# A change to a kernel

A Trainium2 kernel in raw Bass. Each change is traced through the code before it is run; then its result is given, and at the end why.

## The inputs

The reference program's inputs, by name, type and shape:

~~~text
L0_attn_x: float32 [8, 256, 128]
L0_attn_Wq: float32 [128, 128]
L0_attn_bq: float32 [128]
L0_attn_Wk: float32 [128, 128]
L0_attn_bk: float32 [128]
L0_attn_Wv: float32 [128, 128]
L0_attn_bv: float32 [128]
L0_attn_Wo: float32 [128, 128]
L0_attn_bo: float32 [128]
L0_ffn_wg: float32 [64, 128]
L0_ffn_shared_w1: float32 [768, 128]
L0_ffn_shared_w2: float32 [128, 384]
L0_ffn_expert_w1: float32 [64, 768, 128]
L0_ffn_expert_w2: float32 [64, 128, 384]
L1_attn_Wq: float32 [4, 128, 128]
L1_attn_bq: float32 [4, 128]
L1_attn_Wk: float32 [4, 128, 128]
L1_attn_bk: float32 [4, 128]
L1_attn_Wv: float32 [4, 128, 128]
L1_attn_bv: float32 [4, 128]
L1_attn_Wo: float32 [4, 128, 128]
L1_attn_bo: float32 [4, 128]
L1_attn_W1: float32 [4, 128, 512]
L1_attn_b1: float32 [4, 512]
L1_attn_W2: float32 [4, 512, 128]
L1_attn_b2: float32 [4, 128]
L1_attn_ln1_s: float32 [4, 128]
L1_attn_ln1_b: float32 [4, 128]
L1_attn_ln2_s: float32 [4, 128]
L1_attn_ln2_b: float32 [4, 128]
L1_attn_lnf_s: float32 [128]
L1_attn_lnf_b: float32 [128]
L1_ffn_w_router: float32 [128]
L1_ffn_w_block: float32 [128, 128]
~~~

## The kernel

This version passes the check below. Parts that the changes do not touch are left out, as marked.

~~~python
from contextlib import ExitStack
import numpy as np
import concourse.bass as bass
from concourse import mybir
ALU = mybir.AluOpType
ACT = mybir.ActivationFunctionType
AX = mybir.AxisListType
F32 = mybir.dt.float32
F16 = mybir.dt.float16
I32 = mybir.dt.int32
U32 = mybir.dt.uint32
P = 128
D = 128
BATCH, SEQ = 8, 256
TOK = BATCH * SEQ
TILES = TOK // P
GT = 4
GROUP = GT * P
GROUPS = TOK // GROUP
HEADS, DH = 16, 8
# ... lines 21 to 26 left out
LAYERS, FF = 4, 512
FFB = FF // P
# ... lines 29 to 42 left out
C_BEFORE = C_PE + 2 * D
# ... lines 44 to 73 left out
        self.eng, self.sem, self.n, self.off = eng, sem, 0, 0
# ... lines 75 to 87 left out
def program(nc, cst, xt0, xr0, l0w, l0p, l0r, bo0, l0s, ew, l1w, l1p, l1r, fin_r, mod_w, out):
    with ExitStack() as ctx:
# ... lines 90 to 92 left out
        def sem(name):
            if name not in sems:
                sems[name] = ctx.enter_context(nc.semaphore(name))
            return sems[name]
# ... lines 97 to 99 left out
        C = sb("consts", [C_ALL])
# ... lines 101 to 125 left out
        A = carve([("xt", (TOK,), F32), ("w", (4 * P,), F32), ("z", (2, GT, 2 * D), F32), ("kp", (2, GT, D), F32),
# ... lines 127 to 139 left out
        NORMS = {"first": (0, 0), "combine": (0, GROUPS), "final": (0, 2 * GROUPS),
                 "norm1": (1, 0), "second": (1, GROUPS * LAYERS), "norm2": (2, 0), "last": (2, GROUPS * LAYERS)}
# ... lines 142 to 147 left out
        rstd = sb("rstd", [6, GT])
# ... lines 149 to 173 left out
        B = carve([("h", (GROUPS, GT, D), F32), ("ht", (GROUPS, GROUP), F32), ("q", (GROUPS, GROUP), F32),
                   ("z", (GROUPS, GT * Z), F32), ("kp", (GROUPS, GT, D), F32), ("eq", (2, GROUP), F32),
# ... lines 176 to 178 left out
        late = [B["kp"][:, m] for m in range(GROUPS)] + [B["eq"][:, m] for m in range(2)]
        late = [(a if len(a.shape) == 2 else a.rearrange("p i d -> p (i d)")) for a in late]
        layer_cols = sb("layer_cols", [LAYERS, LP])
        bq_up = sb("bq_up", [LAYERS])
# ... lines 183 to 199 left out
        def tiles(buf, g):
            return buf[:, GT * g:GT * (g + 1)]
# ... lines 202 to 205 left out
        def norm_stats(v, ch, kind, n, g, src, shifted=False):
            s = 2 * NORMS[kind][0] + g % 2
            for i in range(GT):
                k = ch.did(v.bn_stats(stats[:, s, i, :], src[:, i, :]))
            ch.after(k)
            v.sem_inc(sem("steps"))
            for i in range(GT):
                k = ch.did(v.bn_aggr(mv[:, s, i, :], stats[:, s, i, :]))
            ch.after(k)
            if shifted or kind in ("first", "second", "last"):
                v.tensor_scalar(neg_mean[:, s, :], mv[:, s, :, 0], -1.0, None, ALU.mult)
            v.tensor_scalar(veps[:, s, :], mv[:, s, :, 1], EPS_LN, None, ALU.add).then_inc(
                sem(f"var{NORMS[kind][0]}_ready"), 1)
        def norm_rstd(pool, kind, n, g):
            which, before = NORMS[kind]
            s = 2 * which + g % 2
            pool.wait_ge(sem(f"var{which}_ready"), before + n + 1)
            pool.tensor_tensor(rstd[:, s, :], veps[:, s, :], minus_half[:], ALU.pow).then_inc(
                sem(f"rstd{which}_ready"), 1)
        def norm_shift(pool, kind, n, g):
            which, before = NORMS[kind]
            s = 2 * which + g % 2
# ... lines 228 to 245 stand in the diff
        LAG = 2
        FIRST, REST = range(0, 3), range(3, RB)
        def tiles_at(buf, g):
            return buf[:, bass.ds(g * GT, GT), :]
        flat_ring = ring[:].rearrange("p j n -> p (j n)")
        w_qkv, w_o = flat_ring[:, 0:3 * P], flat_ring[:, 3 * P:4 * P]
        w_up, w_down = flat_ring[:, 4 * P:8 * P], flat_ring[:, 8 * P:12 * P]
        at = LW
        lrows = flat_ring[:, at:at + 4 * LAYERS * D].rearrange("p (l n) -> p l n", l=LAYERS)
        at += 4 * LAYERS * D
        mod_sb, fin_rows = flat_ring[:, at:at + 2 * D], flat_ring[:, at + 2 * D:at + 4 * D]
        at += 4 * D
        scores = flat_ring[:, at:at + 2 * GROUP].rearrange("p (s n) -> p s n", s=2)
        at += 2 * GROUP
        at_spare = at
        spare = [hidden[:].rearrange("p a n -> p (a n)")[:, TOPK * D * k:TOPK * D * (k + 1)] for k in range(4)]
        spare += [flat_ring[:, at + TOPK * D * k:at + TOPK * D * (k + 1)] for k in range(4)]
        spare += [arena[:, at_relu + TOPK * D * k:at_relu + TOPK * D * (k + 1)] for k in range(6)]
        spare += [gates[:].rearrange("p i e -> p (i e)"), logits[:].rearrange("p i e -> p (i e)")]
        def returned_in(i):
            experts = 16 * NE // RING
            if i < 2:
# ... lines 268 to 279 left out
        x2, state, plus = x1, shared, x1t[:].rearrange("p (i d) -> p i d", d=D)
        ITEMS = GROUPS * LAYERS
        def pipeline(eng, fill, slot, tail, body=None):
            fill()
            with eng.Fori(1, LAYERS) as l:
# ... lines 285 to 290 left out
            slot(ITEMS - 1, ITEMS - 1, 1)
            tail()
        def item(k, back):
            return 0 <= k - back < ITEMS
# ... lines 295 to 322 left out
        def key_value_parts(g, odd, t):
            out = A["kvp"][:, g % 2, t, :].rearrange("p (e o h d) -> p o e h d", o=2, h=HEADS, d=DH)[:, odd]
            kp = A["kp"][:, g % 2, t, :].rearrange("p (h d) -> p h d", d=DH)
            val = A["z"][:, g % 2, t, D:2 * D].rearrange("p (e o h) -> p o e h", o=2, h=HEADS)[:, odd]
            return (out, kp.unsqueeze(1).to_broadcast([P, DH // 2, HEADS, DH]),
# ... lines 328 to 334 left out
        def _(sp):
# ... lines 336 to 353 left out
            for g in range(GROUPS):
                sp.wait_ge(sem("x1_ready"), g + 1)
                sp.dma_start(rows[:, GT * g:GT * g + GT, 0:D], tiles(x1, g)).then_inc(sem("rows_out"), 16)
                if g:
                    sp.wait_ge(sem("gates_ready"), g)
                    sp.dma_start(rows[:, GT * (g - 1):GT * g, D:ROUTED], tiles(gates, g - 1)).then_inc(sem("rows_out"), 16)
            sp.wait_ge(sem("gates_ready"), GROUPS)
            sp.dma_start(rows[:, GT * (GROUPS - 1):, D:ROUTED], tiles(gates, GROUPS - 1)).then_inc(sem("rows_out"), 16)
# ... lines 362 to 364 left out
            sp.wait_ge(sem("rows_mm"), NE + LAG - 1)
            sp.dma_start(w_qkv, l1w[0][:, 0:3 * P]).then_inc(sem("second_xt_then_qkv_in"), 16)
            sp.dma_start(layer_cols[:], l1p).then_inc(sem("cols_in"), 16)
            sp.dma_start(lrows, l1r.rearrange("l a d -> l (a d)").partition_broadcast(P)).then_inc(sem("rows_in"), 16)
            sp.dma_start(w_o, l1w[0][:, 3 * P:4 * P]).then_inc(sem("wo_then_o_in"), 16)
            mine = returned_dram.rearrange("(i p k) d -> i p (k d)", p=P, k=TOPK)
            for u in range(BACK):
                sp.wait_ge(sem(f"scattered{u}"), 16 * RB * len(range(u, NEG, BACK)))
            for i in range(TILES):
                sp.dma_start(spare[i], mine[i]).then_inc(returned_in(i)[0], 16)
            sp.dma_start(w_up, l1w[0][:, 4 * P:8 * P]).then_inc(sem("xt_then_up_in"), 16)
            sp.dma_start(w_down, l1w[0][:, 8 * P:12 * P]).then_inc(sem("sw_then_down_in"), 16)
            sp.dma_start(mod_sb, mod_w).then_inc(sem("l0p_then_mod_in"), 16)
            sp.dma_start(fin_rows, fin_r.rearrange("a d -> (a d)").partition_broadcast(P)).then_inc(sem("xr_then_fin_in"), 16)
            with sp.Fori(1, LAYERS) as l:
                w = l1w[bass.ds(l, 1)].rearrange("a p n -> (a p) n")
                sp.wait_ge(sem("kv1_mm"), 2 * GROUPS * l)
                sp.dma_start(w_qkv, w[:, 0:3 * P]).then_inc(sem("second_xt_then_qkv_in"), 16)
                sp.wait_ge(sem("out1_mm"), GROUPS * l)
                sp.dma_start(w_o, w[:, 3 * P:4 * P]).then_inc(sem("wo_then_o_in"), 16)
                sp.wait_ge(sem("up_mm"), FFB * GROUPS * l)
                sp.dma_start(w_up, w[:, 4 * P:8 * P]).then_inc(sem("xt_then_up_in"), 16)
                sp.wait_ge(sem("down_mm"), GROUPS * l)
# ... lines 388 to 393 stand in the diff
        def _(pe):
            cum, ones = C[:, C_CUM:C_CUM + P], C[:, C_ONES:C_ONES + P]
            tile_of = lambda t: slice(P * t, P * t + P)
            def project_first(g):
                if g == 1:
                    pe.wait_ge(sem("second_xt_then_qkv_in"), 16)
                if g == 2:
                    pe.wait_ge(sem("xt_then_up_in"), 16)
                if g:
                    pe.wait_ge(sem("q_parts"), g)
                if g >= 2:
                    pe.wait_ge(sem("rden_ready"), g - 1)
                if g >= 3:
                    pe.wait_ge(sem("logits_ready"), g - 2)
                pe.matmul(bank[0][:], w0[:, W_Q:W_Q + P], cols(xt, g), start=True, stop=True).then_inc(sem("q_mm_then_score_mm"), 1)
                for h in range(2):
                    if g:
                        pe.wait_ge(sem("z0_ready"), 2 * (g - 1) + h + 1)
                    if g >= 2 and h == 0:
                        pe.wait_ge(sem("inv_den_ready"), g - 1)
                    if g >= 3 and h == 1:
                        pe.wait_ge(sem("x1t_ready"), g - 2)
# ... lines 416 to 420 left out
            def sum_keys(g):
# ... lines 422 to 425 left out
                for t in range(GT):
                    if t % 2:
                        pe.matmul(to[:, tile_of(t)], A["kp"][:, g % 2, t - 1, :], ones, start=True, stop=False)
                    mm = pe.matmul(to[:, tile_of(t)], A["kp"][:, g % 2, t, :], cum, start=(t % 2 == 0), stop=True)
# ... lines 430 to 442 left out
            def first_state(g):
# ... lines 444 to 447 left out
                for b in range(2):
                    mm = pe.matmul(bank[1][:, P * b:P * b + P], A["kp"][:, g % 2, 2 * b, :],
# ... lines 450 to 536 left out
            def shared_hidden(g, f):
# ... lines 538 to 549 left out
                up, plain = hidden_banks(m)
                pe.matmul(bank[up][:], sw1[:, P * (FB + f):P * (FB + f) + P], cols(x1t, g), start=True, stop=True)
# ... lines 552 to 671 left out
            for n in range(NE):
                Q, j = n // EG, n % EG
                if n >= LAG:
                    done = expert_result(n - LAG)
                if j == 0 and Q >= 2:
                    done = turn_results(Q - 2, 1)
                elif j in (1, 2) and Q < NEG - 1:
                    done = turn_inputs(Q + 1, j - 1)
                elif j == 3 and Q >= 1:
                    done = turn_results(Q - 1, 0)
                if n:
                    done.then_inc(sem("rows_mm"), 1)
# ... lines 684 to 722 left out
            def turn(src, b, done):
                for t in range(GT):
                    mm = pe.transpose(bank[b][:, P * t:P * t + P], src[:, t, :], ident)
                mm.then_inc(sem(done), 1)
# ... lines 727 to 751 left out
            def sum_kv(n, k, g):
# ... lines 753 to 755 left out
                elif k >= 2:
                    pe.wait_ge(sem("x_ready"), n + 2 if k < ITEMS - 1 else ITEMS + 1)
                for t in range(GT):
                    mm = pe.matmul(bank[5][:, (D + 1) * (t // 2):(D + 1) * (t // 2 + 1)], B["kp"][:, g, t, :],
# ... lines 760 to 762 left out
                pe.wait_ge(sem("kvm_ready"), n + 1)
                if k >= 2:
                    pe.wait_ge(sem("relu_ready"), FFB * (n - 1))
                for t in range(GT):
                    mm = pe.matmul(bank[6 + t // 2][:, (D + HEADS) * (t % 2):(D + HEADS) * (t % 2 + 1)],
                                   B["q"][:, g, P * t:P * t + P], kvm(g)[:, t // 2, :], start=True, stop=True)
                mm.then_inc(sem("num_mm"), 1)
            def turn_attention(n, k, g):
                pe.wait_ge(sem("an1_ready"), n + 1)
                if k >= 1:
                    pe.wait_ge(sem("at_ready"), n)
                turn(B["h"][:, g], 1, "turned2")
            def output(n, k, g, l):
                pe.wait_ge(sem("wo_then_o_in"), 16 * (l + 2))
                pe.wait_ge(sem("at_ready"), n + 1)
                if k < 2:
                    pe.wait_ge(sem("q1_ready"), n + 1)
                elif k < ITEMS - 1:
                    pe.wait_ge(sem("q1_ready"), n + 2)
                else:
                    pe.wait_ge(sem("mid_ready"), n)
                for t in range(GT):
                    mm = pe.matmul(bank[2][:, P * t:P * t + P], B["ht"][:, g, P * t:P * t + P], w_o,
# ... lines 786 to 792 stand in the diff
                    pe.wait_ge(sem("ht_ready"), n + 3)
                else:
                    pe.wait_ge(sem("h2t_ready"), n)
                turn(B["h"][:, g], 0, "turned3")
            def up(n, k, g, l):
                pe.wait_ge(sem("xt_then_up_in"), 16 * (l + 2))
                pe.wait_ge(sem("h2t_ready"), n + 1)
                for f in range(FFB):
                    if k >= ITEMS - 2 and (f < 2 or k == ITEMS - 1):
                        pe.wait_ge(sem("relu_ready"), FFB * (n - 1) + f + 1)
                    elif f == 0:
                        pe.wait_ge(sem("z_ready"), 2 * (n + (3 if k else 2)))
                    elif f == 2:
                        pe.wait_ge(sem("an1_ready"), n + 2)
                    pe.matmul(bank[(3, 4, 6, 7)[f]][:], w_up[:, P * f:P * f + P], B["ht"][:, g], start=True,
                              stop=True).then_inc(sem("up_mm"), 1)
            def down(n, k, g, l):
                pe.wait_ge(sem("sw_then_down_in"), 16 * (l + 2))
                pe.wait_ge(sem("relu_ready"), FFB * (n + 1))
                if k < ITEMS - 2:
                    pe.wait_ge(sem("kvm_ready"), n + 3)
                else:
                    pe.wait_ge(sem("x_ready"), GROUPS + n)
                for t in range(GT):
                    for f in range(FFB):
                        mm = pe.matmul(bank[5][:, P * t:P * t + P],
                                       B["relu"][:, g % 2, f, P * t:P * t + P], w_down[:, P * f:P * f + P],
                                       start=(f == 0), stop=(f == FFB - 1))
                mm.then_inc(sem("down_mm"), 1)
            def turn_x3(g):
# ... lines 823 to 825 left out
                else:
                    pe.wait_ge(sem("at_ready"), ITEMS)
                turn(state[:, GT * g:GT * g + GT], 1, "turned_x3")
            def score(g):
                if g == 0:
                    pe.wait_ge(sem("l0p_then_mod_in"), 48)
                    pe.wait_ge(sem("mid_ready"), ITEMS)
# ... lines 833 to 842 left out
            def transform(g):
                if g:
                    pe.wait_ge(sem("gelu_ready"), g)
                else:
                    pe.wait_ge(sem("h2t_ready"), ITEMS)
                for t in range(GT):
                    mm = pe.matmul(bank[0][:, P * t:P * t + P], B["ht"][:, g, P * t:P * t + P], mod_sb[:, P:2 * P],
                                   start=True, stop=True)
                mm.then_inc(sem("block_mm"), 1)
            def slot(t, k, l):
                g = k % GROUPS
                sum_kv(t - 1, k - 1, (g - 1) % GROUPS)
                turn_norm1(t, k, g)
                attend(t - 1, k - 1, (g - 1) % GROUPS)
                project(t, k, g, layer_of(l, k, 0))
                turn_attention(t - 1, k - 1, (g - 1) % GROUPS)
                turn_norm2(t - 2, k - 2, (g - 2) % GROUPS)
                down(t - 3, k - 3, (g - 3) % GROUPS, layer_of(l, k, 3))
                output(t - 1, k - 1, (g - 1) % GROUPS, layer_of(l, k, 1))
                up(t - 2, k - 2, (g - 2) % GROUPS, layer_of(l, k, 2))
            def tail():
                last, g = ITEMS - 1, GROUPS - 1
                sum_kv(last, last, g)
                attend(last, last, g)
                down(last - 2, last - 2, g - 2, LAYERS - 1)
                turn_attention(last, last, g)
# ... lines 869 to 881 stand in the diff
                    score(f)
                    transform(f)
                    own_scores(f)
                turn_x3(3)
                score(3)
                own_scores(3)
                transform(3)
            def sum_rows(i, b, t):
                landed, count = returned_in(i)
                pe.wait_ge(landed, count)
                for k in range(TOPK):
                    mm = pe.matmul(bank[b][:, tile_of(t)], ident, spare[i][:, D * k:D * k + D], start=(k == 0),
                                   stop=(k == TOPK - 1))
                mm.then_inc(sem("rows_summed"), 1)
            def fill():
                sum_rows(3, 0, 3)
                sum_rows(GT + 2, 6, 2)
                sum_rows(GT + 3, 6, 3)
                sum_rows(2 * GT, 1, 0)
                sum_rows(2 * GT + 1, 1, 1)
                turn_norm1(0, 0, 0)
                project(0, 0, 0, 0)
# ... lines 904 to 913 left out
                turn_norm2(0, 0, 0)
# ... lines 915 to 918 left out
                up(0, 0, 0, 0)
# ... lines 920 to 925 left out
        def _(act):
# ... lines 927 to 952 left out
            def keep_logits(g):
                act.wait_ge(sem("logits_mm"), g + 1)
                act.activation(tiles(logits, g), bank3(0, NE), ACT.Copy).then_inc(sem("logits_ready"), 1)
            def exp_gates(g):
# ... lines 957 to 961 left out
                act.activation(tiles(best_exp, g), tiles(best_exp, g), ACT.Exp).then_inc(sem("best_exp_ready"), 1)
# ... lines 963 to 985 left out
            for g in range(GROUPS):
# ... lines 987 to 989 left out
                if g:
                    norm_apply_scalar(act, "first", g - 1, g - 1, A["xs"], tiles(x1, g - 1), "x1_ready")
# ... lines 992 to 1012 left out
            norm_apply_scalar(act, "first", GROUPS - 1, GROUPS - 1, A["xs"], tiles(x1, GROUPS - 1), "x1_ready")
# ... lines 1014 to 1068 left out
            def norm2_columns(n, g, l):
                act.wait_ge(sem("turned3"), n + 1)
                act.sem_inc(sem("steps"))
                act.activation(B["ht"][:, g], bank[0][:], ACT.Identity, bias=layer_col(l, 4),
                               scale=layer_col(l, 3)).then_inc(sem("h2t_ready"), 1)
            def relus(n, g, l, which=range(FFB)):
                for f in which:
                    act.wait_ge(sem("up_mm"), FFB * n + f + 1)
                    act.sem_inc(sem("steps"))
                    act.activation(B["relu"][:, g % 2, f], bank[(3, 4, 6, 7)[f]][:], ACT.Relu,
                                   bias=layer_col(l, 5 + f)).then_inc(sem("relu_ready"), 1)
            def apply_second(g):
                norm_apply_scalar(act, "second", g, g, B["h"][:, g], tiles(state, g), "x3_ready")
            def keep_x3t(g):
                act.wait_ge(sem("turned_x3"), g + 1)
                act.activation(B["ht"][:, g], bank[1][:], ACT.Copy).then_inc(sem("x3t_ready"), 1)
# ... lines 1085 to 1091 left out
                act.activation(own_s[:, GT * g:GT * g + GT], bank3(1)[:, :, 0], ACT.Copy).then_inc(sem("own_ready"), 1)
            def gelu(g):
                act.wait_ge(sem("block_mm"), g + 1)
                act.activation(B["q"][:, g].rearrange("p (i d) -> p i d", d=D), bank3(0),
                               ACT.Gelu_apprx_tanh).then_inc(sem("gelu_ready"), 1)
            def twice(g):
                act.activation(B["kp"][:, g], tiles(state, g), ACT.Copy, scale=2.0).then_inc(sem("twice_ready"), 1)
            def slot(t, k, l):
                g = k % GROUPS
                if item(k, 0):
                    norm1_columns(t, g, layer_of(l, k, 0))
                    exp_q(t, k, g, layer_of(l, k, 0))
                if item(k, 1):
                    attention_columns(t - 1, (g - 1) % GROUPS)
                if item(k, 2):
                    norm2_columns(t - 2, (g - 2) % GROUPS, layer_of(l, k, 2))
                if item(k, 0):
                    exp_k(t, k, g)
                if item(k, 2):
                    relus(t - 2, (g - 2) % GROUPS, layer_of(l, k, 2))
            def tail():
                last, g = ITEMS - 1, GROUPS - 1
# ... lines 1114 to 1130 stand in the diff
                twice(1)
                keep_x3t(2)
                apply_second(3)
                keep_scores(2)
                gelu(2)
                keep_own(2)
                twice(2)
                keep_x3t(3)
                keep_scores(3)
# ... lines 1140 to 1147 stand in the diff
                norm_apply_scalar(act, "norm1", g, g, tiles(state, g), B["h"][:, g], "h1_ready")
            def fill():
                act.activation(B["ek"][:, 0, 0, 0:1], minus_one[:], ACT.Exp)
                norm1_columns(0, 0, 0)
                exp_q(0, 0, 0, 0)
                begin_x(1)
                exp_k(0, 0, 0)
                apply_norm1(1)
                attention_columns(0, 0)
                norm1_columns(1, 1, 0)
                begin_x(2)
                exp_q(1, 1, 1, 0)
                exp_k(1, 1, 1)
                norm2_columns(0, 0, 0)
                apply_norm1(2)
                relus(0, 0, 0, (0, 1))
                begin_x(3)
                relus(0, 0, 0, (2, 3))
                attention_columns(1, 1)
                norm1_columns(2, 2, 0)
                exp_q(2, 2, 2, 0)
                exp_k(2, 2, 2)
# ... lines 1170 to 1173 left out
        def _(pool):
# ... lines 1175 to 1185 left out
            def key_values(g, odd, which):
                for t in which:
                    pool.tensor_tensor(*key_value_parts(g, odd, t), ALU.mult).then_inc(sem("kvp_ready"), 1)
            def add_bias(g):
# ... lines 1190 to 1192 left out
                pool.tensor_tensor(tiles(xr, g), tiles(xr, g), bo_bc[:].unsqueeze(1).to_broadcast([P, GT, D]),
# ... lines 1194 to 1197 left out
            for g in range(GROUPS):
                if g:
                    norm_rstd(pool, "first", g - 1, g - 1)
# ... lines 1201 to 1208 left out
            norm_rstd(pool, "first", GROUPS - 1, GROUPS - 1)
# ... lines 1210 to 1251 left out
            def add_bo(n, g, l):
                pool.wait_ge(sem("h1_ready"), n + 1)
                pool.sem_inc(sem("steps"))
                pool.tensor_tensor(tiles(plus, g), tiles(state, g), row_of(l, 2), ALU.add).then_inc(sem("plus_bo"), 1)
            def add_b2(n, g, l):
                pool.wait_ge(sem("mid_ready"), n + 1)
                pool.sem_inc(sem("steps"))
                pool.tensor_tensor(tiles(plus, g), tiles(state, g), row_of(l, 3), ALU.add).then_inc(sem("plus_b2"), 1)
            def scale_shift_early(kind, g):
                norm_rstd(pool, kind, g, g)
                norm_shift(pool, kind, g, g)
            def fill():
                norm_rstd(pool, "combine", 0, 0)
                norm_rstd(pool, "norm1", 0, 0)
# ... lines 1266 to 1270 left out
                norm_rstd(pool, "norm2", 0, 0)
# ... lines 1272 to 1279 left out
            def slot(t, k, l):
                g = k % GROUPS
                add_bo(t, g, layer_of(l, k, 0))
                add_b2(t - 2, (g - 2) % GROUPS, layer_of(l, k, 2))
                norm_rstd(pool, "norm2", t - 2, g - 2)
                if item(k, -1):
                    norm_rstd(pool, "norm1", t + 1, g + 1)
                if k == ITEMS - 1:
                    norm_rstd(pool, "final", 0, 0)
                    add_last_bias(3)
            def add_last_bias(g):
                pool.wait_ge(sem("xr_then_fin_in"), 32)
                pool.wait_ge(sem("x_ready"), g + 1)
                pool.tensor_tensor(tiles(x2, g), tiles(x2, g), fin_rows[:, D:2 * D].unsqueeze(1).to_broadcast([P, GT, D]),
                                   ALU.add).then_inc(sem("plus_lnf"), 1)
            def scale_shift(kind, done, f):
                if f >= 2:
                    pool.wait_ge(sem(done), f - 1)
                norm_rstd(pool, kind, f, f)
                norm_shift(pool, kind, f, f)
            def add_x3(f):
                pool.wait_ge(sem("gelu_ready"), f + 1)
                pool.tensor_tensor(B["q"][:, f], B["q"][:, f], tiles(state, f).rearrange("p i d -> p (i d)"),
                                   ALU.add).then_inc(sem("processed_ready"), 1)
            def tail():
# ... lines 1305 to 1312 stand in the diff
                norm_rstd(pool, "final", 2, 2)
                scale_shift("second", "x3_ready", 2)
                add_x3(0)
                norm_rstd(pool, "final", 3, 3)
# ... lines 1317 to 1324 stand in the diff
            pool.wait_ge(sem("rows_in"), 16)
            pipeline(pool, fill, slot, tail)
        @block.vector
        def _(v):
            ch = Chain(v, sem("vector_step"))
            v.wait_ge(sem("l0p_then_mod_in"), 32)
            ch.after(ch.did(v.tensor_scalar(kv_bias[:, 0:D], kv_bias[:, 0:D], 1.0, None, ALU.add)))
            def add_kv_bias(g):
                if g >= 2:
                    v.wait_ge(sem("kvp_ready"), products_done(g - 2, 1))
                    v.wait_ge(sem("state0_mm"), g - 1)
                for h in range(2):
                    v.wait_ge(sem("kv_mm"), 2 * g + h + 1)
                    v.tensor_tensor(A["z"][:, g % 2, 2 * h:2 * h + 2, :],
                                    bank[1 + h][:].rearrange("p (i n) -> p i n", i=2),
                                    kv_bias[:].unsqueeze(1).to_broadcast([P, 2, 2 * D]), ALU.add).then_inc(
                        sem("z0_ready"), 1)
            def query(g):
                v.wait_ge(sem("q_parts"), g + 1)
                if g >= 2:
                    v.wait_ge(sem("sums_mm"), 5 * (g - 1))
                v.scalar_tensor_tensor(A["q"][:, g % 2], A["eq"], 1.0, A["rq"], ALU.min, ALU.add).then_inc(
                    sem("q0_ready"), 1)
            def key(g):
# ... lines 1349 to 1352 left out
                v.scalar_tensor_tensor(A["kp"][:, g % 2], A["ek"], 1.0, A["z"][:, g % 2, :, 0:D], ALU.min,
# ... lines 1354 to 1380 left out
            def first_residual(g):
# ... lines 1382 to 1385 left out
                v.tensor_tensor(A["xs"], bank3(7 if g < GROUPS - 1 else 1), tiles(xr, g), ALU.add).then_inc(sem("xs_ready"), 1)
                v.wait_ge(sem("xs_ready"), g + 1)
                norm_stats(v, ch, "first", g, g, A["xs"])
            def best_of(g):
# ... lines 1390 to 1393 left out
                v.tensor_scalar(minus_top[:, GT * g:GT * g + GT], tiles(best8, g)[:, :, 0], -1.0, None, ALU.mult)
                v.tensor_tensor(tiles(best_exp, g), tiles(best8, g), tiles(best8, g)[:, :, 0:1].to_broadcast([P, GT, TOPK]),
# ... lines 1396 to 1417 left out
            def invert_sums(g):
                v.wait_ge(sem("best_exp_ready"), g + 1)
                ch.after(ch.did(v.tensor_reduce(top_sum[:, GT * g:GT * g + GT], tiles(best_exp, g), AX.X, ALU.add)))
# ... lines 1421 to 1605 left out
            def add_base(g):
                if g < SOON:
                    v.wait_ge(sem("shared_ready"), g + 1)
                    rows = tiles(shared, g)
# ... lines 1610 to 1612 left out
                v.tensor_tensor(tiles(shared, g), rows, tiles(x1, g), ALU.add).then_inc(sem("base_ready"), 1)
# ... lines 1614 to 1622 left out
            H = B["h"]
# ... lines 1624 to 1626 left out
            def add_rows(g, first, count):
# ... lines 1628 to 1631 left out
                return ch.did(v.tensor_tensor(H[:, g, first:first + count, :], rows[:, :, 0:D], rows[:, :, D:2 * D], ALU.add))
# ... lines 1633 to 1636 left out
            def add_to_base(g, first, count, rows):
                return ch.did(v.tensor_tensor(H[:, g, first:first + count], rows,
                                              tiles(shared, g)[:, first:first + count], ALU.add))
            def collect_first(k):
                v.wait_ge(sem("base_ready"), 1)
                ch.after(k)
                add_to_base(0, 0, 3, H[:, 0, 0:3])
                v.wait_ge(sem("rows_summed"), 1)
                ch.after(add_to_base(0, 3, 1, bank3(0)[:, 3:4]))
                norm_stats(v, ch, "combine", 0, 0, H[:, 0])
            def collect_second(k):
                v.wait_ge(sem("base_ready"), 2)
                ch.after(k)
                add_to_base(1, 0, 2, H[:, 1, 0:2])
                v.wait_ge(sem("rows_summed"), 3)
                ch.after(add_to_base(1, 2, 2, bank3(6)[:, 2:4]))
                norm_stats(v, ch, "combine", 1, 1, H[:, 1], shifted=True)
# ... lines 1654 to 1661 left out
            def combine_stats(g, k):
                ch.after(k)
                norm_stats(v, ch, "combine", g, g, H[:, g], shifted=True)
            def begin_state(g):
                if g == 0:
                    norm_apply(v, "combine", g, g, H[:, g], tiles(x2, g), "x2_ready")
                v.wait_ge(sem("x2_ready"), g + 1)
                for h in range(2):
                    ins = v.scalar_tensor_tensor(state[:, GT * g + 2 * h:GT * g + 2 * h + 2, :],
# ... lines 1671 to 1684 left out
            def features_k(n, g):
                v.wait_ge(sem("ek_ready"), n + 1)
                v.scalar_tensor_tensor(B["kp"][:, g], B["ek"][:, g % 2], 1.0, zrow(g)[:, :, 0:D], ALU.min,
# ... lines 1688 to 1695 left out
            def divide(n, g):
# ... lines 1697 to 1704 left out
                for h in range(2):
                    ins = v.tensor_tensor(
                        H[:, g, 2 * h:2 * h + 2, :].rearrange("p i (h d) -> p i h d", d=DH),
# ... lines 1708 to 1710 left out
            def residual1(n, g):
                v.wait_ge(sem("out1_mm"), n + 1)
                v.wait_ge(sem("plus_bo"), n + 1)
                v.tensor_tensor(tiles(state, g), bank3(2), tiles(plus, g), ALU.add).then_inc(sem("mid_ready"), 1)
            def residual2(n, g):
                v.wait_ge(sem("down_mm"), n + 1)
                v.wait_ge(sem("plus_b2"), n + 1)
                v.tensor_tensor(tiles(state, g), bank3(5), tiles(plus, g), ALU.add).then_inc(sem("x_ready"), 1)
            def stats_final(f):
                v.wait_ge(sem("x_ready"), ITEMS + f + 1)
                norm_stats(v, ch, "final", f, f, tiles(state, f))
            def scale_final(g):
                b = 2 * NORMS["final"][0] + g % 2
                if g == 0:
                    v.wait_ge(sem("xr_then_fin_in"), 32)
                for t in range(GT):
                    k = ch.did(v.scalar_tensor_tensor(H[:, g, t, :], tiles(state, g)[:, t, :], mv[:, b, t, 0:1],
                                                      fin_rows[:, 0:D], ALU.subtract, ALU.mult))
                return k
            def shift_final(g, scaled):
                b = 2 * NORMS["final"][0] + g % 2
                v.wait_ge(sem("rstd0_ready"), NORMS["final"][1] + g + 1)
                v.wait_ge(sem("plus_lnf"), g + 1)
                ch.after(scaled)
                for t in range(GT):
                    k = ch.did(v.scalar_tensor_tensor(H[:, g, t, :], H[:, g, t, :], rstd[:, b, t:t + 1],
                                                      tiles(x2, g)[:, t, :], ALU.mult, ALU.add))
                return k
            def stats_second(g, shifted):
                if g >= 2:
                    v.wait_ge(sem(SHIFTS["second"][0]), SHIFTS["second"][1] + g - 1)
                ch.after(shifted)
                norm_stats(v, ch, "second", g, g, H[:, g])
            before = C[:, C_BEFORE:C_BEFORE + 2 * SEQ].rearrange("p (h n) -> p h n", h=2)
            junk = B["ek"].rearrange("p s i d -> p (s i d)")
            def choose(g):
                v.wait_ge(sem("own_ready"), g + 1)
                for t in range(GT):
                    i = GT * g + t
                    k = ch.did(v.scalar_tensor_tensor(junk[:, SEQ * t:SEQ * t + SEQ],
                                                      scores[:, g % 2, SEQ * (t // 2):SEQ * (t // 2 + 1)],
                                                      own_s[:, i:i + 1], before[:, t % 2, :], ALU.subtract, ALU.is_gt,
                                                      accum_out=place_s[:, i:i + 1]))
                ch.after(k)
                gs = slice(GT * g, GT * g + GT)
                v.tensor_scalar(chosen_m[:, gs], place_s[:, gs], float(KEEP), None, ALU.is_lt).then_inc(sem("chosen"), 1)
            def blend(g):
                v.wait_ge(sem("processed_ready"), g + 1)
                v.wait_ge(sem("twice_ready"), g + 1)
                v.wait_ge(sem("chosen"), g + 1)
                if g >= 2:
                    v.wait_ge(sem("shift_last"), g - 1)
                gl = B["q"][:, g].rearrange("p (i d) -> p i d", d=D)
                for t in range(GT):
                    i = GT * g + t
                    k = ch.did(v.copy_predicated(B["kp"][:, g, t, :], chosen_m[:, i:i + 1].bitcast(U32).to_broadcast([P, D]),
                                                 gl[:, t, :]))
                ch.after(k)
                norm_stats(v, ch, "last", g, g, B["kp"][:, g])
            def stats_norm1(n, g, shifted=False):
                v.wait_ge(sem("x_ready"), n + 1)
                norm_stats(v, ch, "norm1", n, g, tiles(state, g), shifted)
# ... lines 1773 to 1779 stand in the diff
                late_product(FB * SOON + 5)
                add_tiles(0, 0, 2)
                collect_first(add_tiles(0, 2, 1))
                add_tiles(1, 0, 1)
                begin_state(0)
                stats_norm1(0, 0)
                k = add_tiles(1, 1, 1)
                apply_norm1(0, 0)
                collect_second(k)
                add_base(SOON + 1)
                features(0, 0, 0)
                features_k(0, 0)
                begin_state(1)
                stats_norm1(1, 1, shifted=True)
                mask_kv(0, 0)
                k = collect_third()
                divide(0, 0)
                combine_stats(2, k)
                residual1(0, 0)
                stats_norm2(0, 0)
                apply_norm2(0, 0)
                features(1, 1, 0)
                features_k(1, 1)
                begin_state(2)
                stats_norm1(2, 2, shifted=True)
# ... lines 1805 to 1810 left out
                stats_norm1(3, 3, shifted=True)
                features(2, 2, 0)
                features_k(2, 2)
            def slot(t, k, l):
                g = k % GROUPS
                mask_kv(t - 1, (g - 1) % GROUPS)
                stats_norm2(t - 2, (g - 2) % GROUPS)
                divide(t - 1, (g - 1) % GROUPS)
                apply_norm2(t - 2, (g - 2) % GROUPS)
                features(t, g, layer_of(l, k, 0))
                features_k(t, g)
                residual2(t - 3, (g - 3) % GROUPS)
                if item(k, -1):
                    stats_norm1(t + 1, (g + 1) % GROUPS)
                if k == ITEMS - 1:
                    stats_final(0)
                residual1(t - 1, (g - 1) % GROUPS)
                if item(k, -1):
                    apply_norm1(t + 1, (g + 1) % GROUPS)
            def stats_norm2(n, g):
                v.wait_ge(sem("mid_ready"), n + 1)
                norm_stats(v, ch, "norm2", n, g, tiles(state, g))
            def tail():
                last, g = ITEMS - 1, GROUPS - 1
# ... lines 1835 to 1848 stand in the diff
                stats_final(2)
                shifted = shift_final(2, scale_final(2))
                stats_second(2, shifted)
                choose(0)
                residual2(last, g)
                stats_final(3)
                shifted = shift_final(3, scale_final(3))
                stats_second(3, shifted)
                blend(0)
# ... lines 1858 to 1863 stand in the diff
                v.memset(zrow(g)[:, :, 2 * D:Z], 1.0)
            v.wait_ge(sem("cols_in"), 16)
            v.wait_ge(sem("rows_in"), 16)
            v.tensor_scalar(bq_up[:], layer_cols[:, :, 0], 1.0, None, ALU.add)
            ch.after(ch.did(v.tensor_scalar(lrows[:, :, 0:D], lrows[:, :, 0:D], 1.0, None, ALU.add)))
            steps = GROUPS * (2 * 2 * GT + 1 + 3)
            def body(l):
                if l is None:
                    ch.end_loop(LAYERS - 1)
                else:
                    ch.loop(l - 1, steps)
            pipeline(v, fill, slot, tail, body)
def pack(inputs):
    a = {k: np.asarray(v) for k, v in inputs.items()}
    c = np.ascontiguousarray
    x = a["L0_attn_x"].reshape(TOK, D)
    by_value = lambda m: m.reshape(-1, HEADS, DH).transpose(0, 2, 1).reshape(-1, D)
    wv, bv = by_value(a["L0_attn_Wv"].T), by_value(a["L0_attn_bv"])[0]
    wo = a["L0_attn_Wo"].T.reshape(HEADS, DH, D).transpose(1, 0, 2).reshape(D, D)
    sw2 = a["L0_ffn_shared_w2"].T.reshape(FB, P, D).transpose(1, 0, 2).reshape(P, FB * D)
    w1 = a["L0_ffn_expert_w1"].transpose(0, 2, 1)
    w2 = a["L0_ffn_expert_w2"].transpose(0, 2, 1).reshape(NE, FB, P, D).transpose(0, 2, 1, 3).reshape(NE, P, FB * D)
    lw2 = a["L1_attn_W2"].reshape(LAYERS, FFB, P, D).transpose(0, 2, 1, 3).reshape(LAYERS, P, FFB * D)
    b1 = a["L1_attn_b1"].reshape(LAYERS, FFB, P).transpose(0, 2, 1)
# ... lines 1888 to 1905 left out
def kernel(**inputs):
# ... lines 1907 to 1910 left out
    aps = [nc.dram_tensor(k, v.shape, mybir.dt.from_np(v.dtype), kind="ExternalInput").ap() for k, v in arrays.items()]
    out = nc.dram_tensor("out", (P, TILES, D), F32, kind="ExternalOutput").ap()
# ... lines 1913 to 1916 left out
~~~

## The check

Each version is built for the chip and then run in the instruction-level simulator with its race detector on. The run must end, and the outputs must be finite and agree with the reference within bounds. A version can fail by a data race, a semaphore race, a deadlock, NaN or inf, wrong values, a read of memory that it has not written, or a refusal by the build. The simulator fills memory that was never written with NaN and refuses most reads of bytes that still belong to an earlier tile. The race detector takes semaphore waits and drains, with what follows from them, as order. Queue order serves between TensorE's matmuls and transposes, except in the row-tile case below; on another engine it does not order a compute instruction's write after an earlier compute instruction's read, whatever the distance. It also counts as data races, when nothing orders them, two engines on one PSUM bank and 32-partition quadrant, reads included; two matmuls from different row tiles of one tiling mode into one bank and quadrant; and two Pool instructions in which different Q7 cores both read or both write the same 16 partitions, the cores being counted from each operand's start partition. A wait on an engine's compute instruction covers its earlier compute instructions. Most reads of SBUF or PSUM bytes last written under another tensor's name are refused, padding included.

## Change 1, to the kernel above

~~~diff
--- before.py
+++ after.py
@@ -228,18 +228,18 @@
             pool.wait_ge(sem(f"rstd{which}_ready"), before + n + 1)
             pool.tensor_tensor(shift[:, s, :], neg_mean[:, s, :], rstd[:, s, :], ALU.mult).then_inc(
                 sem(SHIFTS[kind][0]), 1)
-        def norm_apply_scalar(act, kind, n, g, src, dst, done):
+        def norm_apply_scalar(act, kind, n, g, src, dst, done, which=range(GT)):
             s = 2 * NORMS[kind][0] + g % 2
             act.wait_ge(sem(SHIFTS[kind][0]), SHIFTS[kind][1] + n + 1)
-            for i in range(GT):
+            for i in which:
                 ins = act.activation(dst[:, i, :], src[:, i, :], ACT.Identity, bias=shift[:, s, i:i + 1],
                                      scale=rstd[:, s, i:i + 1])
             ins.then_inc(sem(done), 1)
-        def norm_apply(v, kind, n, g, src, dst, done):
-            which, before = NORMS[kind]
-            s = 2 * which + g % 2
-            v.wait_ge(sem(f"rstd{which}_ready"), before + n + 1)
-            for i in range(GT):
+        def norm_apply(v, kind, n, g, src, dst, done, which=range(GT)):
+            norm, before = NORMS[kind]
+            s = 2 * norm + g % 2
+            v.wait_ge(sem(f"rstd{norm}_ready"), before + n + 1)
+            for i in which:
                 ins = v.tensor_scalar(dst[:, i, :], src[:, i, :], mv[:, s, i, 0:1], rstd[:, s, i:i + 1],
                                       ALU.subtract, ALU.mult)
             ins.then_inc(sem(done), 1)
@@ -388,6 +388,8 @@
                 sp.dma_start(w_down, w[:, 8 * P:12 * P]).then_inc(sem("sw_then_down_in"), 16)
             for g in range(GROUPS):
                 sp.wait_ge(sem("out_ready"), g + 1)
+                if g == GROUPS - 1:
+                    sp.wait_ge(sem("h2_then_last_ready"), ITEMS + 1)
                 sp.dma_start(tiles(out, g), B["h"][:, g]).then_inc(sem("out_done"), 16)
             sp.wait_ge(sem("out_done"), 16 * GROUPS)
         @block.tensor
@@ -786,7 +788,7 @@
                                    start=True, stop=True)
                 mm.then_inc(sem("out1_mm"), 1)
             def turn_norm2(n, k, g):
-                pe.wait_ge(sem("h2_ready"), n + 1)
+                pe.wait_ge(sem("h2_then_last_ready"), n + 1)
                 if k == 0:
                     pe.wait_ge(sem("ht_ready"), n + 2)
                 elif k < ITEMS - 2:
@@ -869,13 +871,13 @@
                 turn_norm2(last - 1, last - 1, g - 1)
                 output(last, last, g, LAYERS - 1)
                 up(last - 1, last - 1, g - 1, LAYERS - 1)
+                turn_norm2(last, last, g)
                 down(last - 1, last - 1, g - 1, LAYERS - 1)
+                up(last, last, g, LAYERS - 1)
                 turn_x3(0)
-                turn_norm2(last, last, g)
                 score(0)
-                up(last, last, g, LAYERS - 1)
+                down(last, last, g, LAYERS - 1)
                 own_scores(0)
-                down(last, last, g, LAYERS - 1)
                 transform(0)
                 for f in (1, 2):
                     turn_x3(f)
@@ -1114,17 +1116,17 @@
                 attention_columns(last, g)
                 norm2_columns(last - 1, g - 1, LAYERS - 1)
                 relus(last - 1, g - 1, LAYERS - 1)
+                norm2_columns(last, g, LAYERS - 1)
                 apply_second(0)
+                relus(last, g, LAYERS - 1)
                 keep_x3t(0)
-                norm2_columns(last, g, LAYERS - 1)
                 keep_scores(0)
-                relus(last, g, LAYERS - 1)
+                apply_second(1)
                 keep_own(0)
-                apply_second(1)
                 gelu(0)
                 twice(0)
+                keep_x3t(1)
                 apply_second(2)
-                keep_x3t(1)
                 keep_scores(1)
                 gelu(1)
                 keep_own(1)
@@ -1140,8 +1142,9 @@
                 keep_own(3)
                 gelu(3)
                 twice(3)
-                for f in range(GROUPS):
+                for f in range(GROUPS - 1):
                     norm_apply_scalar(act, "last", f, f, B["kp"][:, f], B["h"][:, f], "out_ready")
+                norm_apply_scalar(act, "last", g, g, B["kp"][:, g], B["h"][:, g], "out_ready", range(GT // 2))
             def begin_x(g):
                 norm_apply_scalar(act, "combine", g, g, B["h"][:, g], tiles(x2, g), "x2_ready")
             def apply_norm1(g):
@@ -1305,8 +1308,8 @@
                 last, g = ITEMS - 1, GROUPS - 1
                 norm_rstd(pool, "norm2", last - 1, g - 1)
                 add_b2(last - 1, g - 1, LAYERS - 1)
+                norm_rstd(pool, "norm2", last, g)
                 scale_shift("second", "x3_ready", 0)
-                norm_rstd(pool, "norm2", last, g)
                 add_b2(last, g, LAYERS - 1)
                 norm_rstd(pool, "final", 1, 1)
                 scale_shift("second", "x3_ready", 1)
@@ -1317,8 +1320,10 @@
                 scale_shift("second", "x3_ready", 3)
                 add_x3(1)
                 scale_shift("last", "out_ready", 0)
+                pool.wait_ge(sem("var2_ready"), NORMS["last"][1] + 2)
                 add_x3(2)
                 scale_shift("last", "out_ready", 1)
+                pool.wait_ge(sem("var2_ready"), NORMS["last"][1] + 3)
                 add_x3(3)
                 scale_shift("last", "out_ready", 2)
                 scale_shift("last", "out_ready", 3)
@@ -1773,7 +1778,7 @@
             def apply_norm1(n, g):
                 norm_apply(v, "norm1", n, g, tiles(state, g), H[:, g], "h1_ready")
             def apply_norm2(n, g):
-                norm_apply(v, "norm2", n, g, tiles(state, g), H[:, g], "h2_ready")
+                norm_apply(v, "norm2", n, g, tiles(state, g), H[:, g], "h2_then_last_ready")
             def fill():
                 late_product(FB * SOON + 4)
                 add_base(SOON)
@@ -1835,14 +1840,15 @@
                 mask_kv(last, g)
                 stats_norm2(last - 1, g - 1)
                 divide(last, g)
-                norm_apply(v, "norm2", last - 1, g - 1, tiles(state, g - 1), H[:, g - 1], "h2_ready")
-                shifted = shift_final(0, scale_final(0))
-                stats_second(0, shifted)
+                norm_apply(v, "norm2", last - 1, g - 1, tiles(state, g - 1), H[:, g - 1], "h2_then_last_ready")
+                scaled = scale_final(0)
                 residual2(last - 2, g - 2)
                 residual1(last, g)
                 stats_norm2(last, g)
+                shifted = shift_final(0, scaled)
+                norm_apply(v, "norm2", last, g, tiles(state, g), H[:, g], "h2_then_last_ready")
+                stats_second(0, shifted)
                 stats_final(1)
-                norm_apply(v, "norm2", last, g, tiles(state, g), H[:, g], "h2_ready")
                 shifted = shift_final(1, scale_final(1))
                 residual2(last - 1, g - 1)
                 stats_second(1, shifted)
@@ -1858,6 +1864,7 @@
                 for f in range(1, GROUPS):
                     choose(f)
                     blend(f)
+                norm_apply(v, "last", g, g, B["kp"][:, g], H[:, g], "h2_then_last_ready", range(GT // 2, GT))
             for u in range(BACK):
                 v.wait_ge(sem(f"scattered{u}"), 16 * RB * len(range(u, NEG, BACK)))
             for g in range(GROUPS):
~~~

### Trace

1. The hunks in order.
- `norm_apply_scalar` and `norm_apply` gain a `which` tile list; the old local `which` becomes `norm`.
- SP waits for `h2_then_last_ready` >= ITEMS + 1 before the group-3 output DMA.
- PE's `turn_norm2` waits on the renamed semaphore.
- PE tail: `turn_norm2(15)` moves before `down(14)`, `up(15)` before `turn_x3(0)`, `down(15)` after `score(0)`; banks 0, 3, 4, 6, 7, 5, 1.
- Act tail: `norm2_columns(15)`, `relus(15)`, `apply_second(1)` and `keep_x3t(1)` move earlier. The last "last" apply covers tiles 0 and 1 only.
- Pool tail: `norm_rstd("norm2", 15)` moves before `scale_shift("second", 0)`; two waits on `var2_ready` are added.
- Vector: the increment is renamed; the tail is reordered around `shift_final(0)` and `norm_apply` 15; a new apply covers tiles 2 and 3 of "last".

2. Numbers: GROUPS = 4, ITEMS = 16, last = 15, g = 3. `NORMS["last"]` is (2, 16), "norm2" is (2, 0), "final" is (0, 8), "second" is (1, 16). Slots for "norm2"/"last" are 4 and 5, for "final" 0 and 1, for "second" 2 and 3.

3. The helper rename: does any line in `norm_apply` still use `which` as the norm index? `s = 2 * norm + g % 2` and `f"rstd{norm}_ready"` use the new name, and the loop uses `which`. Default calls still run four tiles and increment once.

4. Counts on `h2_then_last_ready`: each norm2 apply adds 1, so 16 after item 15; PE asks n + 1, at most 16. The "last" apply makes 17, and SP asks 17. All increments come from the vector engine in its order, and the last one cannot precede the norm2 ones, so no other increment can meet SP's wait. Any omitted user of the old name is not visible; every printed user is renamed.

5. Vector tail against PE. The new order is `norm_apply` 14, `scale_final(0)`, `residual2(13)`, `residual1(15)`, `stats_norm2(15)`, `shift_final(0)`, `norm_apply` 15, `stats_second(0)`, `stats_final(1)`. `residual2(13)` needs `down_mm` 14: PE's `down(13)` precedes everything moved. `residual1(15)` needs `out1_mm` 16: `output(15)` comes before the moved `turn_norm2(15)`. So `norm_apply` 15 is reachable if pool gives `rstd2_ready` 16.

6. Pool: `norm_rstd("norm2", 14)`, `add_b2(14)`, `norm_rstd("norm2", 15)` waiting for `var2_ready` 16, then `scale_shift("second", 0)` waiting for `var1_ready` 17. The vector engine issues `stats_norm2(15)` before `stats_second(0)`, the same order. Between them `shift_final(0)` needs `rstd0_ready` 9, which pool gave in its last slot, and `plus_lnf` 1, which pool's earlier `add_last_bias(0)` gave. No cycle.

7. PE: `turn_norm2(15)` waits for `h2_then_last_ready` 16 and `h2t_ready` 15, the act read of bank 0 for item 14. `down(14)` waits for `relu_ready` 60 and `x_ready` 18 (4 initial plus 14 residuals, through `residual2(13)`); act runs `relus(14)` before `norm2_columns(15)`. `up(15)` waits for `h2t_ready` 16 and, for each f, `relu_ready` 57 to 60, so the four hidden banks have been read. Act's `apply_second(0)` stands between `norm2_columns(15)` and `relus(15)`; it needs pool's "second" 0, which needs `stats_second(0)`, none of them behind `relus(15)`.

8. `down(15)` waits for `relu_ready` 64 and `x_ready` 19, so `residual2(14)`. That follows `shift_final(1)`, which needs `norm_rstd("final", 1)`, behind `add_b2(15)` (`mid_ready` 16) and "second" 0. None needs `own_scores(0)` or `transform(0)`. PE's `score(0)` ahead of it needs x3t of group 0: act does `keep_x3t(0)` after `relus(15)`, which needs only `up(15)`. `score` waits in the omitted lines are not visible; its printed `mid_ready` 16 is met.

9. Act afterwards: `apply_second(1)` now precedes `keep_own(0)`. It needs `stats_second(1)`, which stands before `choose(0)` in the vector stream, so `own_ready` is not needed first. `keep_x3t(1)` now precedes `apply_second(2)`; PE's `turn_x3(1)` needs `apply_second(1)` and `keep_own(0)`, both issued before `keep_x3t(1)` in act, and comes after `transform(0)`. `apply_second(2)` needs `stats_second(2)`, also before `choose(0)`. The chain closes at `residual2(15)`, needing `down(15)` only.

10. Pool's added waits. `var2_ready` 18 before `add_x3(2)` needs `blend(1)`: it asks `processed_ready` 2, given by `add_x3(1)` just before, `twice_ready` 2 and `chosen` 2. `twice(1)` stands before `keep_x3t(2)` in act. `var2_ready` 19 before `add_x3(3)` needs `blend(2)`: `processed_ready` 3, and `shift_last` 1, both issued earlier by pool. Then `blend(3)` needs `processed_ready` 4 and `shift_last` 2: `add_x3(3)` and "last" 1 precede. `scale_shift("last", ..., 2)` needs `out_ready` 1, act's first "last" apply, after `gelu(3)` and `twice(3)`, which ask nothing of these pool waits. No hang.

11. Vector hazards, since the Trainium skill's VectorE page says the DRAIN does not make a same-engine read-after-write safe. `shift_final(0, scaled)` still has `ch.after(scaled)`, and `stats_second(0, shifted)` has `ch.after(shifted)`; the unchained `norm_apply` 15 in between writes H[:, 3], not H[:, 0]. `norm_apply` 15 reads state[3] after `residual1(15)`: `stats_norm2` waits for `mid_ready` 16. It overwrites H[:, 3], last read by `turn_attention(15)`, which `out1_mm` 16 covers. Its reads of `mv` slot 5 and state[3] precede the next writers, `stats` "last" 1 and `residual2(15)`; `down_mm` 16 lies downstream of `turn_norm2(15)`, so they are ordered.

12. Buffers for the moved act work. `norm2_columns(15)` writes ht[:, 3], read before by `output(15)`, which precedes `turned3` 16 on PE. `relus(15)` writes relu slot 1, read by `down(13)`, earlier than `up_mm` 61. `norm2_columns(15)` reads bank 0 before `transform(0)` writes it: its wait is `h2t_ready` ITEMS. `residual2(14)` reads bank 5 before `down(15)` by `x_ready` 19.

13. The split final apply. Who wrote its operands? kp[:, 3] by `twice(3)`, which `blend(3)` waits for, and then by `copy_predicated`, then `ch.after(k)`; `mv` slot 5 by `bn_aggr`, then `ch.after(k)`; `rstd` slot 5 by pool, `rstd2_ready` 16 + 3 + 1 = 20. The writes go to H[:, 3, 2:4], act's to H[:, 3, 0:2]: disjoint. Could act's `apply_second(3)` still be reading H[:, 3]? `blend(3)` waits for `processed_ready` 4, whose pool add follows `gelu_ready` 4, later in act than `apply_second(3)`. The vector's own reads in `stats_second(3)` ended under `ch.after`. All operands are SBUF with per-partition scalars, the form already used by norm2.

14. Output: SP waits for `out_ready` 4 and `h2_then_last_ready` 17, so both halves have landed before the DMA. Slot reuse of `rstd` 5 by "last" 3 waits for `out_ready` 2, act's reader of "last" 1; the vector did not read "last" 1's rstd. The values are the same formula, (x - mean) * rstd.

15. Weighing: no cycle, unordered access or wrong operand was found in the printed lines. The riskiest new access is the vector write of H[:, 3, 2:4], closed by `processed_ready` 4 on one side and SP's wait for 17 on the other. The remaining doubt is in omitted waits of `score`, `own_scores` and `turn_x3`. The forecast is a pass.

Verdict before the run: it passes the check (chance of passing: 90 in 100).

### Result

The version passed the check.

## Why change 1 passed

A near version failed with a semaphore race:

~~~text
SemaphoreRace: DVE (I-6796) increments semaphore 135:out_ready from 3 to 4 and is not ordered after SP (I-286)'s wait for it >= 3, which can be met by Activation (I-3996) (incremented it to 3) and also by this update: on hardware the wait may pass after either.
~~~

From that version to this one:

~~~diff
--- before.py
+++ after.py
@@ -388,5 +388,7 @@
                 sp.dma_start(w_down, w[:, 8 * P:12 * P]).then_inc(sem("sw_then_down_in"), 16)
             for g in range(GROUPS):
-                sp.wait_ge(sem("out_ready"), g + 1 + g // (GROUPS - 1))
+                sp.wait_ge(sem("out_ready"), g + 1)
+                if g == GROUPS - 1:
+                    sp.wait_ge(sem("h2_then_last_ready"), ITEMS + 1)
                 sp.dma_start(tiles(out, g), B["h"][:, g]).then_inc(sem("out_done"), 16)
             sp.wait_ge(sem("out_done"), 16 * GROUPS)
@@ -787,5 +789,5 @@
                 mm.then_inc(sem("out1_mm"), 1)
             def turn_norm2(n, k, g):
-                pe.wait_ge(sem("h2_ready"), n + 1)
+                pe.wait_ge(sem("h2_then_last_ready"), n + 1)
                 if k == 0:
                     pe.wait_ge(sem("ht_ready"), n + 2)
@@ -1777,5 +1779,5 @@
                 norm_apply(v, "norm1", n, g, tiles(state, g), H[:, g], "h1_ready")
             def apply_norm2(n, g):
-                norm_apply(v, "norm2", n, g, tiles(state, g), H[:, g], "h2_ready")
+                norm_apply(v, "norm2", n, g, tiles(state, g), H[:, g], "h2_then_last_ready")
             def fill():
                 late_product(FB * SOON + 4)
@@ -1839,5 +1841,5 @@
                 stats_norm2(last - 1, g - 1)
                 divide(last, g)
-                norm_apply(v, "norm2", last - 1, g - 1, tiles(state, g - 1), H[:, g - 1], "h2_ready")
+                norm_apply(v, "norm2", last - 1, g - 1, tiles(state, g - 1), H[:, g - 1], "h2_then_last_ready")
                 scaled = scale_final(0)
                 residual2(last - 2, g - 2)
@@ -1845,5 +1847,5 @@
                 stats_norm2(last, g)
                 shifted = shift_final(0, scaled)
-                norm_apply(v, "norm2", last, g, tiles(state, g), H[:, g], "h2_ready")
+                norm_apply(v, "norm2", last, g, tiles(state, g), H[:, g], "h2_then_last_ready")
                 stats_second(0, shifted)
                 stats_final(1)
@@ -1863,5 +1865,5 @@
                     choose(f)
                     blend(f)
-                norm_apply(v, "last", g, g, B["kp"][:, g], H[:, g], "out_ready", range(GT // 2, GT))
+                norm_apply(v, "last", g, g, B["kp"][:, g], H[:, g], "h2_then_last_ready", range(GT // 2, GT))
             for u in range(BACK):
                 v.wait_ge(sem(f"scattered{u}"), 16 * RB * len(range(u, NEG, BACK)))
~~~

The split of group 3's final normalisation gives its output two producers, Activation for tiles 0 and 1 and the vector engine for tiles 2 and 3. SP must see both without either increment standing in for another.

In the near version the vector half also incremented `out_ready`, and SP waited for 1, 2, 3 and 5. The vector apply waits for `rstd2_ready` 20, raised in Pool's `scale_shift("last", "out_ready", 3)`, whose wait on `out_ready` is only for 2. Nothing orders it after Activation's third increment. With the count at 2, the vector increment could make it 3, and SP could send `B["h"][:, 2]` before Activation had written it. The message names this: the DVE update from 3 to 4 "is not ordered after SP (I-286)'s wait for it >= 3".

Here Activation alone increments `out_ready`, so 1 to 4 name groups 0 to 3. The vector half uses `h2_then_last_ready`. Only the vector engine increments it in the printed lines: 16 norm2 applies, then one more. SP's `sp.wait_ge(sem("h2_then_last_ready"), ITEMS + 1)` asks 17, reachable only with that last increment.

The rule: an increment ordered neither after a wait nor after the increments that the wait counts must not be able to meet it in place of another.

On a chip. No chip run of this version is shown, and a pass in the simulator leaves that open.

The trace in hindsight. The forecast was right. One clause is too strong: step 9 says `residual2(15)` needs `down(15)` only, but it also waits for `plus_b2` 16, from Pool's `add_b2(15)`, which Pool issues before `norm_rstd("final", 1)`, so the conclusion stands. Step 4 decided it: one engine increments `h2_then_last_ready`, 16 norm2 applies plus one give 17, and SP asks 17. Step 14 adds that `out_ready` 4 covers Activation's half. The recounted values agree: `rstd2_ready` 20, `var2_ready` 18 and 19, `x_ready` 18 and 19, `relu_ready` 57 to 64. Step 4 left omitted users of the old name open, and step 8 omitted waits of `score`; the pass settles both for the simulator. Step 6's `plus_lnf` count rested on omitted calls.

To carry over. When one output's work is split between two engines, check whether the second engine's increment can meet an earlier wait on a shared semaphore; a separate count with one incrementing engine, waited for at its final value, removes that stand-in.
